# GNN stack kernel: re-basing the loop-carried semaphore waits (SP, Pool, ACT, DVE and PE) so that first-trip waits carry positive thresholds

A Trainium2 kernel in raw Bass, reviewed for correctness before it was run.

## The reference

~~~python
import numpy as np
import jax
import jax.numpy as jnp
def _softmax(x, axis=-1):
    return jax.nn.softmax(x, axis=axis)
def _gelu(x):
    return jax.nn.gelu(x, approximate=True)
def _silu(x):
    return jax.nn.silu(x)
def _sigmoid(x):
    return jax.nn.sigmoid(x)
def _layernorm(x, axis=-1, eps=1e-05):
    m = jnp.mean(x, axis=axis, keepdims=True)
    v = jnp.var(x, axis=axis, keepdims=True)
    return (x - m) / jnp.sqrt(v + eps)
def _scatter_add(tgt, idx, src, axis=0):
    return tgt.at[idx].add(src)
def _segment_sum(src, seg, n):
    return jax.ops.segment_sum(src, seg, n)
kernel_name = 'mk_adj_preln_d4_adj_r2_b9b0d0'
def setup_inputs(seed: int=0):
    np.random.seed(seed)
    _w = jnp.asarray
    def _rec_inputs():
        import jax
        import jax.numpy as jnp
        _gk = jax.random.key(seed)
        x = -0.0005207 + 1.001 * jax.random.normal(jax.random.fold_in(_gk, 1), (8, 1024, 128), jnp.float32)
        _w = (1.0 + jnp.arange(1024, dtype=jnp.float32)) ** (-0.5)
        _w = _w / _w.mean()
        _pij = jnp.clip(0.0078125 * _w[:, None] * _w[None, :], 0.0, 1.0)
        _a = jax.random.uniform(jax.random.fold_in(_gk, 2), (8, 1024, 1024)) < _pij
        adj = _a.astype(jnp.int32)
        return (x, adj)
    x, adj = _rec_inputs()
    def _L0_gnn_setup():
        import jax, jax.numpy as jnp
        import numpy as np
        B, N, DIN, H, D = (16, 512, 128, 4, 32)
        NEG = -9000000000000000.0
        key = jax.random.key(seed)
        k1, k2, k3, k4 = jax.random.split(key, 4)
        x = jax.random.normal(k1, (B, N, DIN), jnp.float32)
        adj = jax.random.randint(k2, (B, N, N), 0, 2, jnp.int32)
        W = jax.random.normal(k3, (DIN, H * D), jnp.float32) * np.float32(1.0 / np.sqrt(DIN))
        b = jnp.zeros((H * D,), jnp.float32)
        a = jax.random.normal(k4, (2 * D, 1), jnp.float32) * np.float32(0.1)
        return {'x': x, 'adj': adj, 'W': W, 'b': b, 'a': a}
    _L0_gnn_all = _L0_gnn_setup()
    _L0_gnn_in = {k: v for k, v in _L0_gnn_all.items() if k in ('W', 'b', 'a')}
    del _L0_gnn_all
    def _L1_gnn_setup():
        import jax, jax.numpy as jnp
        import numpy as np
        BN_EPS = 0.001
        NEG_INF = -1e+30
        def _masked_row_softmax(adjT):
            mask = adjT != 0
            logits = jnp.where(mask, adjT, NEG_INF)
            p = jax.nn.softmax(logits, axis=-1)
            return jnp.where(mask, p, 0.0)
        def _batch_norm(x, gamma, beta):
            mean = jnp.mean(x, axis=(0, 1), keepdims=True)
            var = jnp.var(x, axis=(0, 1), keepdims=True)
            return (x - mean) * jax.lax.rsqrt(var + BN_EPS) * gamma + beta
        key = jax.random.key(seed)
        ks = jax.random.split(key, 4)
        B, N, F = (1, 4096, 128)
        C0, C1 = (128, 128)
        features = jax.random.normal(ks[0], (B, N, F), dtype=jnp.float32)
        adj = jax.random.randint(ks[1], (B, N, N), 0, 2, dtype=jnp.int32)
        kernel_1 = jax.random.normal(ks[2], (F, C0), dtype=jnp.float32) * (1.0 / np.sqrt(F))
        kernel_2 = jax.random.normal(ks[3], (C0, C1), dtype=jnp.float32) * (1.0 / np.sqrt(C0))
        return {'features': features, 'adj': adj, 'kernel_1': kernel_1, 'bias_1': jnp.zeros((C0,), jnp.float32), 'gamma_1': jnp.ones((C0,), jnp.float32), 'beta_1': jnp.zeros((C0,), jnp.float32), 'kernel_2': kernel_2, 'bias_2': jnp.zeros((C1,), jnp.float32), 'gamma_2': jnp.ones((C1,), jnp.float32), 'beta_2': jnp.zeros((C1,), jnp.float32)}
    _L1_gnn_all = _L1_gnn_setup()
    _L1_gnn_in = {k: v for k, v in _L1_gnn_all.items() if k in ('kernel_1', 'bias_1', 'gamma_1', 'beta_1', 'kernel_2', 'bias_2', 'gamma_2', 'beta_2')}
    del _L1_gnn_all
    def _L2_gnn_setup():
        import jax, jax.numpy as jnp
        import numpy as np
        ALPHA = 0.2
        NEG = -9000000000000000.0
        key = jax.random.key(seed)
        ks = jax.random.split(key, 6)
        B, N, F, H, D = (16, 256, 128, 8, 32)
        x = jax.random.normal(ks[0], (B, N, F), dtype=jnp.float32)
        adj = jax.random.randint(ks[1], (B, N, N), 0, 2, dtype=jnp.int32)
        W1 = jax.random.normal(ks[2], (H, F, D), dtype=jnp.float32) * (1.414 * (6.0 / (F + D)) ** 0.5)
        a1 = jax.random.normal(ks[3], (H, 2 * D), dtype=jnp.float32) * 0.2
        W2 = jax.random.normal(ks[4], (H * D, F), dtype=jnp.float32) * (1.414 * (6.0 / (H * D + F)) ** 0.5)
        a2 = jax.random.normal(ks[5], (2 * F,), dtype=jnp.float32) * 0.2
        return {'x': x, 'adj': adj, 'W1': W1, 'a1': a1, 'W2': W2, 'a2': a2}
    _L2_gnn_all = _L2_gnn_setup()
    _L2_gnn_in = {k: v for k, v in _L2_gnn_all.items() if k in ('W1', 'a1', 'W2', 'a2')}
    del _L2_gnn_all
    def _L3_gnn_setup():
        import jax, jax.numpy as jnp
        import numpy as np
        ALPHA = 0.2
        NEG_INF = -1000000000.0
        key = jax.random.key(seed)
        k1, k2, k3, k4 = jax.random.split(key, 4)
        B, N, F_in, F_out = (4, 2048, 128, 128)
        h = jax.random.normal(k1, (B, N, F_in), dtype=jnp.float32)
        adj = jax.random.randint(k2, (B, N, N), 0, 2, dtype=jnp.int32)
        limW = np.sqrt(6.0 / (F_in + F_out))
        W = jax.random.uniform(k3, (F_in, F_out), jnp.float32, -limW, limW)
        lima = np.sqrt(6.0 / (2 * F_out + 1))
        a = jax.random.uniform(k4, (2 * F_out,), jnp.float32, -lima, lima)
        return {'h': h, 'adj': adj, 'W': W, 'a': a}
    _L3_gnn_all = _L3_gnn_setup()
    _L3_gnn_in = {k: v for k, v in _L3_gnn_all.items() if k in ('W', 'a')}
    del _L3_gnn_all
    return {'x': x, 'adj': adj, 'L0_gnn_W': _L0_gnn_in['W'], 'L0_gnn_b': _L0_gnn_in['b'], 'L0_gnn_a': _L0_gnn_in['a'], 'L1_gnn_kernel_1': _L1_gnn_in['kernel_1'], 'L1_gnn_bias_1': _L1_gnn_in['bias_1'], 'L1_gnn_gamma_1': _L1_gnn_in['gamma_1'], 'L1_gnn_beta_1': _L1_gnn_in['beta_1'], 'L1_gnn_kernel_2': _L1_gnn_in['kernel_2'], 'L1_gnn_bias_2': _L1_gnn_in['bias_2'], 'L1_gnn_gamma_2': _L1_gnn_in['gamma_2'], 'L1_gnn_beta_2': _L1_gnn_in['beta_2'], 'L2_gnn_W1': _L2_gnn_in['W1'], 'L2_gnn_a1': _L2_gnn_in['a1'], 'L2_gnn_W2': _L2_gnn_in['W2'], 'L2_gnn_a2': _L2_gnn_in['a2'], 'L3_gnn_W': _L3_gnn_in['W'], 'L3_gnn_a': _L3_gnn_in['a']}
def reference(x, adj, L0_gnn_W, L0_gnn_b, L0_gnn_a, L1_gnn_kernel_1, L1_gnn_bias_1, L1_gnn_gamma_1, L1_gnn_beta_1, L1_gnn_kernel_2, L1_gnn_bias_2, L1_gnn_gamma_2, L1_gnn_beta_2, L2_gnn_W1, L2_gnn_a1, L2_gnn_W2, L2_gnn_a2, L3_gnn_W, L3_gnn_a):
    import jax
    import jax.numpy as jnp
    def _L0_gnn_ref(x, adj, W, b, a):
        import jax, jax.numpy as jnp
        import numpy as np
        B, N, DIN, H, D = (16, 512, 128, 4, 32)
        NEG = -9000000000000000.0
        Bb, Nn, _ = x.shape
        h = (x @ W + b).reshape(Bb, Nn, H, D)
        a_i, a_j = (a[:D, 0], a[D:, 0])
        e_i = jnp.einsum('bnhd,d->bnh', h, a_i)
        e_j = jnp.einsum('bnhd,d->bnh', h, a_j)
        e = e_i[:, :, None, :] + e_j[:, None, :, :]
        e = jnp.where(e > 0, e, 0.2 * e)
        e = jnp.where(adj[..., None] > 0, e, NEG)
        attn = jax.nn.softmax(e, axis=2)
        out = jnp.einsum('bijh,bjhd->bihd', attn, h)
        return out.reshape(Bb, Nn, H * D)
    def _L1_gnn_ref(features, adj, kernel_1, bias_1, gamma_1, beta_1, kernel_2, bias_2, gamma_2, beta_2):
        import jax, jax.numpy as jnp
        import numpy as np
        BN_EPS = 0.001
        NEG_INF = -1e+30
        def _masked_row_softmax(adjT):
            mask = adjT != 0
            logits = jnp.where(mask, adjT, NEG_INF)
            p = jax.nn.softmax(logits, axis=-1)
            return jnp.where(mask, p, 0.0)
        def _batch_norm(x, gamma, beta):
            mean = jnp.mean(x, axis=(0, 1), keepdims=True)
            var = jnp.var(x, axis=(0, 1), keepdims=True)
            return (x - mean) * jax.lax.rsqrt(var + BN_EPS) * gamma + beta
        adjT = jnp.transpose(adj.astype(jnp.float32), (0, 2, 1))
        w = _masked_row_softmax(adjT)
        region = jnp.matmul(w, features)
        region = jnp.matmul(region, kernel_1) + bias_1
        region = _batch_norm(region, gamma_1, beta_1)
        people = jnp.matmul(jnp.transpose(w, (0, 2, 1)), region)
        people = jnp.matmul(people, kernel_2) + bias_2
        people = _batch_norm(people, gamma_2, beta_2)
        return people
    def _L2_gnn_ref(x, adj, W1, a1, W2, a2):
        import jax, jax.numpy as jnp
        import numpy as np
        ALPHA = 0.2
        NEG = -9000000000000000.0
        mask = adj > 0
        h = jnp.einsum('bnf,hfd->bhnd', x, W1)
        D = h.shape[-1]
        f1 = jnp.einsum('bhnd,hd->bhn', h, a1[:, :D])
        f2 = jnp.einsum('bhnd,hd->bhn', h, a1[:, D:])
        e = jax.nn.leaky_relu(f1[..., :, None] + f2[..., None, :], ALPHA)
        e = jnp.where(mask[:, None, :, :], e, NEG)
        att = jax.nn.softmax(e, axis=-1)
        hp = jnp.einsum('bhij,bhjd->bhid', att, h)
        hp = jax.nn.elu(hp)
        B, H, N, Dh = hp.shape
        xc = hp.transpose(0, 2, 1, 3).reshape(B, N, H * Dh)
        h2 = jnp.einsum('bnk,kc->bnc', xc, W2)
        C = h2.shape[-1]
        g1 = jnp.einsum('bnc,c->bn', h2, a2[:C])
        g2 = jnp.einsum('bnc,c->bn', h2, a2[C:])
        e2 = jax.nn.leaky_relu(g1[:, :, None] + g2[:, None, :], ALPHA)
        e2 = jnp.where(mask, e2, NEG)
        att2 = jax.nn.softmax(e2, axis=-1)
        hp2 = jnp.einsum('bij,bjc->bic', att2, h2)
        return jax.nn.elu(hp2) + x
    def _L3_gnn_ref(h, adj, W, a):
        import jax, jax.numpy as jnp
        import numpy as np
        ALPHA = 0.2
        NEG_INF = -1000000000.0
        F_out = W.shape[1]
        Wh = jnp.einsum('bnf,fo->bno', h, W)
        a_i, a_j = (a[:F_out], a[F_out:])
        si = Wh @ a_i
        sj = Wh @ a_j
        e = si[:, :, None] + sj[:, None, :]
        e = jnp.where(e > 0, e, ALPHA * e)
        e = jnp.where(adj > 0, e, NEG_INF)
        attention = jax.nn.softmax(e, axis=-1)
        h_prime = jnp.einsum('bij,bjo->bio', attention, Wh)
        return jax.nn.elu(h_prime)
    h = jnp.maximum(_layernorm(x, axis=-1), 0.0)
    x = x + _L0_gnn_ref(h, adj, L0_gnn_W, L0_gnn_b, L0_gnn_a)
    h = jnp.maximum(_layernorm(x, axis=-1), 0.0)
    x = x + _L1_gnn_ref(h, adj, L1_gnn_kernel_1, L1_gnn_bias_1, L1_gnn_gamma_1, L1_gnn_beta_1, L1_gnn_kernel_2, L1_gnn_bias_2, L1_gnn_gamma_2, L1_gnn_beta_2)
    h = jnp.maximum(_layernorm(x, axis=-1), 0.0)
    x = x + _L2_gnn_ref(h, adj, L2_gnn_W1, L2_gnn_a1, L2_gnn_W2, L2_gnn_a2)
    h = jnp.maximum(_layernorm(x, axis=-1), 0.0)
    x = x + _L3_gnn_ref(h, adj, L3_gnn_W, L3_gnn_a)
    return x
_drawn_inputs = setup_inputs
def setup_inputs(seed=0):
    import zlib
    import numpy as np
    out = dict(_drawn_inputs(seed))
    spreads = {'L0_gnn_b': (0.0, 0.1),
     'L1_gnn_bias_1': (0.0, 0.8),
     'L1_gnn_gamma_1': (1.0, 0.2),
     'L1_gnn_beta_1': (0.0, 0.1),
     'L1_gnn_bias_2': (0.0, 0.8),
     'L1_gnn_gamma_2': (1.0, 0.2),
     'L1_gnn_beta_2': (0.0, 0.1)}
    factors = {'L3_gnn_a': 3.032}
    for name, (base, spread) in spreads.items():
        noise = np.random.default_rng([zlib.crc32(name.encode()), seed]).standard_normal(out[name].shape)
        drawn = base * np.exp(spread * noise) if base else spread * noise
        out[name] = jnp.asarray(drawn.astype(out[name].dtype))
    for name, factor in factors.items():
        out[name] = (out[name] * factor).astype(out[name].dtype)
    return out
~~~

## The kernel before

This version passed the check below.

Parts that the change does not touch are left out, as marked.

~~~python
from contextlib import ExitStack
import concourse.bass as bass
from concourse import mybir
ALU = mybir.AluOpType
ACT = mybir.ActivationFunctionType
AX = mybir.AxisListType
F32 = mybir.dt.float32
BF16 = mybir.dt.bfloat16
I32 = mybir.dt.int32
U8 = mybir.dt.uint8
P = 128
BANK = 512
LN_EPS = 1e-5
BN_EPS = 1e-3
SLOPE = 0.2
LIFT = 60.0
BIG = float(2 ** 60)
NT = 8
NG = 4
def gnn_stack(nc, x, adj, L0_W, L0_b, L0_a, k1, bias1, gamma1, beta1, k2, bias2, gamma2, beta2,
              W1, a1, W2, a2, L3_W, L3_a, out):
    B, N, F = x.shape
    NTL = N // P
    HALVES = N // BANK
    EDGES = [0, 3, 6, 8]
    assert F == P and NTL == 8 and HALVES == 2
    class Layer:
        def __init__(self, name, H, D, K, act_tiles):
            self.name, self.H, self.D, self.K = name, H, D, K
            self.W = D + 1
            self.HD, self.NC = H * D, H * D + 2 * H
            self.wide = H == 1
            self.act_tiles = act_tiles
            self.s = {}
        def turn(self, b):
            return b + 0 if self is LA else 3 * b + (B + LAYERS.index(self) - 1)
        def norm_turn(self, b):
            return 2 * b if self is LA else 2 * b + (2 * B + (self is LD))
        def elu_turn(self, b):
            return 3 * b + (LAYERS.index(self) - 1)
    TA = (0, 1, 3, 4, 6, 7)
    LA = Layer("l0", 4, L0_W.shape[1] // 4, 1, TA)
    LB = Layer("l2a", W1.shape[0], W1.shape[2], 1, TA)
    LC = Layer("l2b", 1, W2.shape[1], W2.shape[0] // P, ())
    LD = Layer("l3", 1, L3_W.shape[1], 1, ())
    LAYERS = [LA, LB, LC, LD]
    HM, HWM = LB.H, LB.H * LB.W
    x_t = x.rearrange("b (t p) f -> b p t f", p=P)
    out_t = out.rearrange("b (t p) f -> b p t f", p=P)
    x1_dram = nc.dram_tensor("x1_scratch", (B, P, NTL, F), F32, kind="Internal").ap()
    y1_dram = nc.dram_tensor("y1_scratch", (B, P, N), F32, kind="Internal").ap()
    y2_dram = nc.dram_tensor("y2_scratch", (B, P, N), F32, kind="Internal").ap()
    with ExitStack() as ctx:
        def sb(name, shape, dt=F32):
            return ctx.enter_context(nc.sbuf_tensor(name, shape, dt))
        def sem(name):
            return ctx.enter_context(nc.semaphore(name))
# ... lines 58 to 60 left out
        T = sb("T", [P, NT, N], BF16)
        G = sb("G", [P, NG, N], BF16)
# ... lines 63 to 85 left out
        wcat = {L: sb(f"wcat_{L.name}", [P, L.K, L.NC]) for L in LAYERS}
        bcat = sb("bcat", [P, LA.NC])
        k1s, k2s = sb("k1s", [P, P]), sb("k2s", [P, P])
        cols = sb("cols", [P, 8])
# ... lines 90 to 102 left out
        bb = sb("bb", [P, 2, HM, NTL])
        u = sb("u", [P, NTL * LD.W])
        Fr = u[:, 0:N]
        den = sb("den", [P, 2, NTL])
        ps = ctx.enter_context(nc.psum_tensor("ps", [P, 8, BANK], F32))
        atmp = u[:, 0:512]
        abc = {LA: Xf[:, 1, 0:64], LB: Xf[:, 0, 0:512], LC: Xr[:, 0, 0:256], LD: Xr[:, 1, 0:256]}
        shared = {n: sem(n) for n in (
            "proj_ps", "f", "hf", "frow_ps", "mean_ps", "mean", "fhi", "mx", "diag", "fr1", "fmid", "flo",
            "m2_ps", "m2", "g2", "c0", "c1", "expo", "xf", "xhi", "xr", "xmid", "xlo", "fin", "emin", "eexp", "elu")}
        norm = {n: sem(f"ln_{n}") for n in ("stats", "moments", "nmr1", "pow", "rstd", "xn")}
        for L in LAYERS:
            own = ("hT_ps", "hinT", "f1bc", "f1", "t", "t_used", "cmb", "done")
            L.s.update(shared)
            L.s.update({n: sem(f"{L.name}_{n}") for n in own + (("u",) if L.wide else ("ms_ps", "ms", "g", "cmb_free"))})
        q = {n: sem(f"p_{n}") for n in (
            "w_in", "sp_waits", "cst", "wprod", "wred", "adj_in0", "adj_in1", "adj_cvt", "mT_ps", "mT", "m8", "deg0", "deg", "x_in",
            "x1_out", "hi", "r1", "mid", "lo", "reg_ps", "reg",
            "regT_ps", "regT", "y1_ps", "y1", "y1s", "y1_out", "bag0", "bpow0", "bs0", "bt0", "bag1", "bpow1", "bs1",
            "bt1", "y1_in", "z", "G_ps", "Gf", "Ghi", "Gr", "Gmid", "Glo", "mB", "y2_ps", "y2", "y2s", "y2_out",
            "y2_in", "x1_in", "yn", "ynT_ps", "x2", "mC", "out", "emp")}
        block = ctx.enter_context(nc.Block())
# ... lines 125 to 134 left out
        def ones_before(L, t):
            return sum(1 for a in L.act_tiles if a < t)
        @block.sync
        def _(sp):
            for dst, src in (
                (wcat[LA][:, 0, 0:LA.HD], L0_W), (k1s[:, :], k1), (k2s[:, :], k2),
                (wcat[LB][:, 0, 0:LB.HD].rearrange("p (h d) -> p h d", h=LB.H), W1.rearrange("h f d -> f h d")),
                (wcat[LC][:, :, 0:LC.HD], W2.rearrange("(k p) n -> p k n", p=P)),
                (wcat[LD][:, 0, 0:LD.HD], L3_W),
                (bcat[:, 0:LA.HD], L0_b.rearrange("(a n) -> a n", a=1).to_broadcast((P, LA.HD))),
                (abc[LA], L0_a.rearrange("n a -> a n").to_broadcast((P, 64))),
                (abc[LB], a1.rearrange("(a h) n -> a (h n)", a=1).to_broadcast((P, 512))),
                (abc[LC], a2.rearrange("(a n) -> a n", a=1).to_broadcast((P, 256))),
                (abc[LD], L3_a.rearrange("(a n) -> a n", a=1).to_broadcast((P, 256))),
                *((cols[:, n:n + 1], v.rearrange("(p a) -> p a", a=1))
                  for n, v in enumerate((bias1, gamma1, beta1, bias2, gamma2, beta2))),
            ):
                sp.dma_start(dst, src).then_inc(q["w_in"], 16)
            def wait(s, value):
                sp.wait_ge(s, value)
                sp.sem_inc(q["sp_waits"], 1)
            with sp.Fori(0, B) as b:
                wait(LA.s["done"], b)
                sp.dma_start(xc[:, :, :], x_t[b]).then_inc(q["x_in"], 16)
                for t in range(NTL):
                    if t >= 2:
                        wait(q["adj_cvt"], b * NTL + (t - 1))
                    sp.dma_start(stage[:, t % 2, :], adj[b, t * P:(t + 1) * P, :]).then_inc(q[f"adj_in{t % 2}"], 16)
                wait(LA.s["done"], b + 1)
                sp.dma_start(x1_dram[b], xc[:, :, :]).then_inc(q["x1_out"], 16)
                wait(q["y1"], 2 * b + 2)
                sp.dma_start(y1_dram[b], yb).then_inc(q["y1_out"], 16)
                wait(q["y1_out"], b * 16 + 16)
                wait(q["x1_out"], b * 16 + 16)
                wait(q["y1s"], 2 * b + 2)
            with sp.Fori(0, B) as b:
                sp.dma_start(yb, y1_dram[b]).then_inc(q["y1_in"], 16)
                wait(q["y2"], 2 * b + 2)
                sp.dma_start(y2_dram[b], yb).then_inc(q["y2_out"], 16)
                wait(q["y2_out"], b * 16 + 16)
                wait(q["y2s"], 2 * b + 2)
            with sp.Fori(0, B) as b:
                wait(q["out"], b * 16)
                sp.dma_start(yb, y2_dram[b]).then_inc(q["y2_in"], 16)
                sp.dma_start(xc[:, :, :], x1_dram[b]).then_inc(q["x1_in"], 16)
                wait(LD.s["done"], b + 1)
                sp.dma_start(out_t[b], xc[:, :, :]).then_inc(q["out"], 16)
            sp.wait_ge(q["out"], B * 16)
        def pool_rstd(pool, turn):
            s, b = norm, turn
            pool.wait_ge(s["moments"], b * NTL + NTL)
            nc.gpsimd.tensor_tensor(vpe[:, :], mv[:, :, 1], lneps[:, :], ALU.add).then_inc(s["nmr1"], 1)
            nc.gpsimd.tensor_scalar(nm[:, :], mv[:, :, 0], -1.0, None, ALU.mult).then_inc(s["nmr1"], 1)
            pool.wait_ge(s["nmr1"], 2 * b + 2)
            nc.gpsimd.tensor_tensor(rstd[:, :], vpe[:, :], mhalf[:, :], ALU.pow).then_inc(s["pow"], 1)
            pool.wait_ge(s["pow"], b + 1)
            nc.gpsimd.tensor_tensor(nmr[:, :], nm[:, :], rstd[:, :], ALU.mult).then_inc(s["rstd"], 1)
        def pool_parts(pool, b, L):
            for t in range(NTL):
                pool.wait_ge(L.s["xhi"], L.turn(b) * NTL + (t + 1))
                if t >= 2:
                    pool.wait_ge(L.s["xlo"], L.turn(b) * NTL + (t - 1))
                nc.gpsimd.tensor_tensor(xt_view(Xr, L, t), xt_view(Xf, L, t), xp_view(L)[:, t, 0], ALU.subtract)\
                    .then_inc(L.s["xr"], 1)
        @block.gpsimd
        def _(pool):
# ... lines 201 to 210 left out
                               pattern=[[-1, P]], channel_multiplier=1).then_inc(q["cst"], 1)
            for k in range(3):
                pool.affine_select(out=sel[:, :, :], in_=sel[:, :, :], compare_op=ALU.not_equal, fill=1.0,
                                   base=-32 * k, pattern=[[-1, HM + 1], [0, P]], channel_multiplier=1)\
                    .then_inc(q["cst"], 1)
                pool.wait_ge(q["cst"], 10 + k)
            pool.tensor_copy(identB[:, :], identF[:, :]).then_inc(q["cst"], 1)
            with pool.Fori(0, B) as b:
                for t in range(NTL):
                    pool.wait_ge(q["mT"], b * NTL + (t + 1))
                    pool.tensor_copy(mask8[:, b, t, :], mask[:, t, :]).then_inc(q["m8"], 1)
                pool_rstd(pool, 2 * b)
                pool_parts(pool, b, LA)
                pool_rstd(pool, 2 * b + 1)
            for n in range(2):
                if n == 1:
                    with pool.Fori(0, B) as b:
                        pool.wait_ge(q["y2_ps"], 2 * b)
                        for t in range(NTL):
                            pool.tensor_copy(mask[:, t, :], mask8[:, b, t, :]).then_inc(q["mB"], 1)
                pool.wait_ge(q[f"bag{n}"], 2)
                pool.tensor_tensor(bsc[:, n, 1:2], bsc[:, n, 0:1], mhalf[:, 0:1], ALU.pow)\
                    .then_inc(q[f"bpow{n}"], 1)
            with pool.Fori(0, B) as b:
                pool.wait_ge(LD.s["done"], b)
                for t in range(NTL):
                    pool.tensor_copy(mask[:, t, :], mask8[:, b, t, :]).then_inc(q["mC"], 1)
                pool_rstd(pool, 2 * b + 2 * B)
                pool_parts(pool, b, LB)
                pool_parts(pool, b, LC)
                pool_rstd(pool, 2 * b + (2 * B + 1))
                pool_parts(pool, b, LD)
        def act_setup(act, b, L):
            s, W2H = L.s, 2 * L.H
            for k in range(L.K):
                for h in range(HALVES):
                    act.wait_ge(s["hT_ps"], b * (L.K * HALVES) + (k * HALVES + h + 1))
                    nc.scalar.activation(hinT[:, k * N + h * BANK:k * N + (h + 1) * BANK], ps[:, k * HALVES + h, :],
                                         ACT.Copy if L is LC else ACT.Relu).then_inc(s["hinT"], 1)
            act.wait_ge(s["frow_ps"], HALVES * L.turn(b) + HALVES)
            nc.scalar.activation(Fp[0:W2H, :].rearrange("p (a n) -> p a n", a=2), ps[0:W2H, 6:8, :], ACT.Copy)\
                .then_inc(s["fhi"], 1)
            act.wait_ge(s["fr1"], L.turn(b) + 1)
            nc.scalar.activation(Fm[0:W2H, :], Fr[0:W2H, :], ACT.Copy).then_inc(s["fmid"], 1)
            nc.scalar.activation(Fp[32:32 + W2H, :], Fr[0:W2H, :], ACT.Copy).then_inc(s["fmid"], 1)
            act.wait_ge(s["mean_ps"], L.turn(b) + 1)
            nc.scalar.activation(meanb[:, 0:L.H * L.W], ps[:, 1, 0:L.H * L.W], ACT.Copy).then_inc(s["mean"], 1)
            act.wait_ge(s["g2"], L.turn(b) + 1)
            nc.scalar.activation(bb[:, 0, 0:L.H, :], g2[:, 0:L.H, :], ACT.Exp, bias=cols[:, 6:7]).then_inc(s["expo"], 1)
            nc.scalar.activation(bb[:, 1, 0:L.H, :], g2[:, 0:L.H, :], ACT.Exp, scale=SLOPE).then_inc(s["expo"], 1)
            act.wait_ge(s["c1"], L.turn(b) + 1)
            nc.scalar.activation(crow[:, 0:L.H, :], cpos[:, 0:L.H, :], ACT.Exp, scale=SLOPE - 1.0,
                                 bias=cols[:, 6:7]).then_inc(s["expo"], 1)
            for t in range(NTL):
                act.wait_ge(s["xf"], L.turn(b) * NTL + (t + 1))
                nc.scalar.activation(xp_view(L)[:, t, 0], xt_view(Xf, L, t), ACT.Copy).then_inc(s["xhi"], 1)
                act.wait_ge(s["xr"], L.turn(b) * NTL + (t + 1))
                nc.scalar.activation(xp_view(L)[:, t, 1], xt_view(Xr, L, t), ACT.Copy).then_inc(s["xmid"], 1)
        def act_f1(act, b, L, hp, k):
            s = L.s
            act.wait_ge(s["f1bc"], b * (L.H + (not L.wide)) + hp * 2 + (k + 1))
            if not L.wide:
                act.wait_ge(s["t"], (b * L.H + hp * 2 + k) * NTL)
            nc.scalar.activation(F1[:, k, :].rearrange("p (a n) -> p a n", a=2), ps[:, 2 * k:2 * k + 2, :], ACT.Copy)\
                .then_inc(s["f1"], 1)
            act.wait_ge(s["f1"], b * L.H + hp * 2 + (k + 1))
        def act_heads(act, b, L):
            s, na = L.s, len(L.act_tiles)
            for it in range(NTL):
                act.wait_ge(s["ms_ps"], b * NTL + (it + 1))
                nc.scalar.activation(ms_view(L)[:, it], ps[:, 6 + it % 2, 0:L.H * L.W].rearrange(
                    "p (h w) -> p h w", h=L.H), ACT.Copy).then_inc(s["ms"], 1)
            with act.Fori(0, L.H // 2) as hp:
                for k in range(2):
                    h = hp * 2 + k
                    act_f1(act, b, L, hp, k)
                    for n, jt in enumerate(L.act_tiles):
                        c = k * na + n
                        back = (c - NG) % (2 * na)
                        act.wait_ge(s["t"], (b * L.H + hp * 2) * NTL + (
                            NTL + (back // na) * NTL + L.act_tiles[back % na] + 1 - (2 * NTL if c < NG else 0)))
                        nc.scalar.activation(G[:, c % NG, :].rearrange("p (a n) -> p a n", a=2),
                                             F1[:, k, :].rearrange("p (a n) -> p a n", a=2), ACT.Relu, scale=-BIG,
                                             bias=nbf2[:, h, jt:jt + 1]).then_inc(s["g"], 1)
        def act_elu(act, b, L):
            act.wait_ge(L.s["emin"], L.elu_turn(b) + 1)
            nc.scalar.activation(hf[:, 0:NTL * L.HD], hf[:, 0:NTL * L.HD], ACT.Exp).then_inc(L.s["eexp"], 1)
        @block.scalar
        def _(act):
            act.wait_ge(q["cst"], 13)
            with act.Fori(0, B) as b:
                for t in range(NTL):
                    act.wait_ge(q[f"adj_in{t % 2}"], b * (8 * NTL) + (16 * (t // 2) + 16))
                    nc.scalar.activation(adj_nat[:, t, :], stage[:, t % 2, :], ACT.Copy,
                                         accum_out=outdeg[:, t:t + 1]).then_inc(q["adj_cvt"], 1)
                for t in range(NTL):
                    act.wait_ge(q["mT_ps"], b * NTL + (t + 1))
                    nc.scalar.activation(mask[:, t, :], ps[:, t % 4, :].bitcast(BF16), ACT.Copy,
                                         accum_out=indeg[:, t:t + 1]).then_inc(q["mT"], 1)
                act_setup(act, b, LA)
                act_heads(act, b, LA)
                act.wait_ge(norm["xn"], (2 * b + 1) * NTL + NTL)
                nc.scalar.activation(parts[:, :, 0, :], xn[:, :, :], ACT.Relu).then_inc(q["hi"], 1)
# ... lines 314 to 329 left out
            with act.Fori(0, B) as b:
# ... lines 331 to 343 left out
                for h in range(HALVES):
                    act.wait_ge(q["y2_ps"], 2 * b + (h + 1))
                    nc.scalar.activation(yb[:, h * BANK:(h + 1) * BANK], ps[:, h, :], ACT.Identity,
                                         bias=cols[:, 3:4]).then_inc(q["y2"], 1)
            act.wait_ge(q["bt1"], 1)
            with act.Fori(0, B) as b:
# ... lines 350 to 357 left out
                act_elu(act, b, LC)
                act_setup(act, b, LD)
                act_f1(act, b, LD, 0, 0)
                act_elu(act, b, LD)
        def dve_norm(dve, turn):
            s, b = norm, turn
# ... lines 364 to 373 left out
        def dve_setup(dve, b, L):
# ... lines 375 to 377 left out
            for t in range(NTL):
                dve.wait_ge(s["proj_ps"], L.turn(b) * NTL + (t + 1))
                pj = ps[:, 2 + t % 4, :]
                src = pj[:, 0:L.HD].rearrange("p (h d) -> p h d", h=H)
                if L is LA:
                    nc.vector.tensor_tensor(ff[:, 0:H2, t], pj[:, L.HD:L.NC], bcat[:, L.HD:L.NC], ALU.add)\
                        .then_inc(s["f"], 1)
                    nc.vector.tensor_tensor(hv[:, t, :, 0:L.D], src,
                                            bcat[:, 0:L.HD].rearrange("p (h d) -> p h d", h=H), ALU.add)\
                        .then_inc(s["hf"], 1)
                else:
                    nc.vector.tensor_copy(ff[:, 0:H2, t], pj[:, L.HD:L.NC]).then_inc(s["f"], 1)
                    nc.vector.tensor_copy(hv[:, t, :, 0:L.D], src).then_inc(s["hf"], 1)
# ... lines 391 to 413 left out
            for t in range(NTL + 2):
# ... lines 415 to 422 left out
                if t >= 2:
                    dve.wait_ge(s["xmid"], L.turn(b) * NTL + (t - 1))
                    nc.vector.tensor_tensor(xp_view(L)[:, t - 2, 2], xt_view(Xr, L, t), xp_view(L)[:, t - 2, 1],
                                            ALU.subtract).then_inc(s["xlo"], 1)
        def dve_divide(dve, b, L, h, src, rows, step, ndone):
            s = L.s
            n = rows.stop - rows.start
            nc.vector.tensor_tensor(den[:, 0, rows], src[:, :, L.D], empty[:, rows], ALU.add).then_inc(s["cmb"], 1)
            dve.wait_ge(s["cmb"], step + ndone + 1)
            nc.vector.reciprocal(den[:, 1, rows], den[:, 0, rows]).then_inc(s["cmb"], 1)
            dve.wait_ge(s["cmb"], step + ndone + 2)
            nc.vector.tensor_tensor(o_view(L)[:, rows, h, :], src[:, :, 0:L.D],
                                    den[:, 1, rows].unsqueeze(2).to_broadcast((P, n, L.D)), ALU.mult)\
                .then_inc(s["cmb"], 1)
        def dve_combine(dve, b, L, hp, k):
            s, h = L.s, hp * 2 + k
            head = b * L.H + hp * 2 + k
            step = head * 6
            dve.wait_ge(s["t_used"], head * NTL + (NT + NTL))
            dve.wait_ge(s["ms"], b * NTL + NTL)
            acc = ps[:, 4 + 2 * k:6 + 2 * k, 0:4 * 2 * L.W].rearrange("p a (t c w) -> p a t c w", c=2, w=L.W)
            uv = u[:, 0:NTL * L.W].rearrange("p (a t w) -> p a t w", a=2, w=L.W)
            ut = u[:, 0:NTL * L.W].rearrange("p (t w) -> p t w", w=L.W)
            dve.wait_ge(s["cmb"], step)
            for a in range(2):
                nc.vector.tensor_tensor(uv[:, a], ms_view(L)[:, 4 * a:4 * a + 4, h, :], acc[:, a, :, 1, :],
                                        ALU.subtract).then_inc(s["cmb"], 1)
            dve.wait_ge(s["cmb"], step + 2)
            nc.vector.tensor_tensor(ut, ut, crow[:, h, :].unsqueeze(2).to_broadcast((P, NTL, L.W)), ALU.mult)\
                .then_inc(s["cmb"], 1)
            dve.wait_ge(s["cmb"], step + 3)
            nc.vector.tensor_tensor(uv, uv, acc[:, :, :, 0, :], ALU.add).then_inc(s["cmb_free"], 1)
            dve.wait_ge(s["cmb_free"], head + 3)
            dve_divide(dve, b, L, h, ut, slice(0, NTL), step, 3)
        def dve_thresholds(dve, b, L, hp, k):
            s, na, h = L.s, len(L.act_tiles), hp * 2 + k
            head = b * L.H + hp * 2 + k
            dve.wait_ge(s["f1"], head + 1)
            for jt in range(NTL):
                dve.wait_ge(s["t_used"], head * NTL + (jt + 1))
                if jt in L.act_tiles:
                    n = ones_before(L, jt)
                    dve.wait_ge(s["g"], head * na + (n + 1))
                    nc.vector.tensor_tensor(T[:, jt % NT, :], mask[:, jt, :], G[:, (k * na + n) % NG, :], ALU.is_gt)\
                        .then_inc(s["t"], 1)
                else:
                    nc.vector.scalar_tensor_tensor(
                        out=T[:, jt % NT, :].rearrange("p (a n) -> p a n", a=2), in0=F1[:, k, :].rearrange("p (a n) -> p a n", a=2),
                        scalar=nf2[:, h, jt:jt + 1], in1=mask[:, jt, :].rearrange("p (a n) -> p a n", a=2),
                        op0=ALU.is_gt, op1=ALU.mult).then_inc(s["t"], 1)
        def dve_heads(dve, b, L):
            s = L.s
            dve_thresholds(dve, b, L, 0, 0)
            def two_heads(hp, last):
                dve_thresholds(dve, b, L, hp, 1)
                dve_combine(dve, b, L, hp, 0)
                if not last:
                    dve_thresholds(dve, b, L, hp + 1, 0)
                dve_combine(dve, b, L, hp, 1)
            with dve.Fori(0, L.H // 2 - 1) as hp:
                two_heads(hp, False)
            two_heads(L.H // 2 - 1, True)
        def dve_wide(dve, b, L):
            s = L.s
            dve.wait_ge(s["f1"], b + 1)
            dve.wait_ge(s["flo"], L.turn(b) + 1)
            for jt in range(NTL):
                dve.wait_ge(s["t_used"], b * NTL + (jt + 1))
                nc.vector.scalar_tensor_tensor(
                    out=T[:, jt % NT, :].rearrange("p (a n) -> p a n", a=2), in0=F1[:, 0, :].rearrange("p (a n) -> p a n", a=2),
                    scalar=nf2[:, 0, jt:jt + 1], in1=mask[:, jt, :].rearrange("p (a n) -> p a n", a=2),
                    op0=ALU.is_gt, op1=ALU.mult).then_inc(s["t"], 1)
                dve.wait_ge(s["t"], b * NTL + (jt + 1))
                nc.vector.tensor_tensor(G[:, jt % NG, :], mask[:, jt, :], T[:, jt % NT, :], ALU.subtract)\
                    .then_inc(s["u"], 1)
            dve.wait_ge(s["t_used"], b * NTL + (NG + NTL))
            ut = u[:, :].rearrange("p (t w) -> p t w", w=L.W)
            step = b * 9
            for g in range(len(EDGES) - 1):
                lo, hi = EDGES[g], EDGES[g + 1]
                n = hi - lo
                av = ps[:, 5 + g, 0:n * L.W].rearrange("p (t w) -> p t w", w=L.W)
                nc.vector.tensor_tensor(ut[:, lo:hi], av, crow[:, 0, lo:hi].unsqueeze(2).to_broadcast((P, n, L.W)),
                                        ALU.mult).then_inc(s["cmb"], 1)
            dve.wait_ge(s["cmb"], step + 3)
            for g in range(len(EDGES) - 1):
                lo, hi = EDGES[g], EDGES[g + 1]
                av = ps[:, 2 + g, 0:(hi - lo) * L.W].rearrange("p (t w) -> p t w", w=L.W)
                nc.vector.tensor_tensor(ut[:, lo:hi], ut[:, lo:hi], av, ALU.add).then_inc(s["cmb"], 1)
            dve.wait_ge(s["cmb"], step + 6)
            dve_divide(dve, b, L, 0, ut, slice(0, NTL), step, 6)
        def dve_mean(dve, b, L):
            s = L.s
            cm = 6 * L.H if not L.wide else 9
            dve.wait_ge(s["cmb"], b * cm + cm)
            dve.wait_ge(s["mean"], L.turn(b) + 1)
            mvw = meanb[:, 0:L.H * L.W].rearrange("p (h w) -> p h w", w=L.W)[:, :, 0:L.D]
            for t in range(NTL):
                nc.vector.scalar_tensor_tensor(out=o_view(L)[:, t], in0=mvw, scalar=empty[:, t:t + 1],
                                               in1=o_view(L)[:, t], op0=ALU.mult, op1=ALU.add).then_inc(s["fin"], 1)
            dve.wait_ge(s["fin"], L.turn(b) * NTL + NTL)
        def dve_elu(dve, b, L):
            s, n = L.s, NTL * L.HD
            nc.vector.tensor_scalar(hf[:, 0:n], o[:, 0:n], 0.0, None, ALU.min).then_inc(s["emin"], 1)
            dve.wait_ge(s["eexp"], L.elu_turn(b) + 1)
            nc.vector.scalar_tensor_tensor(out=o[:, 0:n], in0=o[:, 0:n], scalar=0.0, in1=hf[:, 0:n],
                                           op0=ALU.max, op1=ALU.add).then_inc(s["elu"], 1)
        @block.vector
        def _(dve):
            wr = [0, 0]
            for L in LAYERS:
                if not L.wide:
                    dve.sem_inc(L.s["t"], NTL)
                    dve.sem_inc(L.s["cmb_free"], 2)
                dve.sem_inc(L.s["t_used"], NG if L.wide else NT)
            dve.wait_ge(q["w_in"], 17 * 16)
            def fold(dst, w, vec, H, D, n):
                av = atmp[:, 0:H * D].rearrange("p (h d) -> p h d", h=H)
                nc.vector.tensor_tensor(av, w, vec, ALU.mult).then_inc(q["wprod"], 1)
                wr[0] += 1
                dve.wait_ge(q["wprod"], wr[0])
                nc.vector.tensor_reduce(dst, av, axis=AX.X, op=ALU.add).then_inc(q["wred"], 1)
                wr[1] += 1
                dve.wait_ge(q["wred"], wr[1])
            for L in LAYERS:
                if L is LB:
                    av = abc[L].rearrange("p (h c d) -> p h c d", c=2, d=L.D)
                    vec = [av[:, :, c, :] for c in range(2)]
                else:
                    av = abc[L].rearrange("p (a c d) -> p a c d", a=1, c=2)
                    vec = [av[:, :, c, :].to_broadcast((P, L.H, L.D)) for c in range(2)]
                for c in range(2):
                    at = slice(L.HD + c * L.H, L.HD + (c + 1) * L.H)
                    for kk in range(L.K):
                        fold(wcat[L][:, kk, at], wcat[L][:, kk, 0:L.HD].rearrange("p (h d) -> p h d", h=L.H),
                             vec[c], L.H, L.D, 0)
                    if L is LA:
                        fold(bcat[:, at], bcat[:, 0:L.HD].rearrange("p (h d) -> p h d", h=L.H), vec[c], L.H, L.D, 0)
            dve.wait_ge(q["cst"], 13)
# ... lines 562 to 575 left out
            with dve.Fori(0, B) as b:
                dve.wait_ge(q["x_in"], b * 16 + 16)
                dve_norm(dve, 2 * b)
                dve_setup(dve, b, LA)
                dve.wait_ge(q["mT"], b * NTL + NTL)
                nc.vector.tensor_scalar(empty[:, :], outdeg[:, :], 0.0, None, ALU.is_equal).then_inc(q["deg0"], 1)
# ... lines 582 to 586 left out
                nc.vector.tensor_copy(rin_all[:, b, :], rin[:, :]).then_inc(q["deg"], 1)
                dve_heads(dve, b, LA)
                dve_mean(dve, b, LA)
                nc.vector.tensor_tensor(xc[:, :, :], xc[:, :, :], o[:, 0:N].rearrange("p (t f) -> p t f", f=F), ALU.add)\
                    .then_inc(LA.s["done"], 1)
                dve.wait_ge(LA.s["done"], b + 1)
                dve_norm(dve, 2 * b + 1)
                dve.wait_ge(q["hi"], b + 1)
# ... lines 595 to 604 left out
            with dve.Fori(0, B) as b:
# ... lines 606 to 610 left out
                for h in range(HALVES):
                    dve.wait_ge(q["y2"], 2 * b + (h + 1))
                    nc.vector.bn_stats(bst[1][:, b * HALVES + h, :], yb[:, h * BANK:(h + 1) * BANK])\
                        .then_inc(q["y2s"], 1)
            batchnorm(1)
            with dve.Fori(0, B) as b:
# ... lines 617 to 631 left out
                dve.wait_ge(LB.s["elu"], LB.elu_turn(b) + 1)
                nc.vector.tensor_scalar(o[:, :], o[:, :], -1.0, None, ALU.add).then_inc(LB.s["done"], 1)
                dve_setup(dve, b, LC)
                dve_wide(dve, b, LC)
# ... lines 636 to 639 left out
                nc.vector.scalar_tensor_tensor(out=ov, in0=ov, scalar=-1.0, in1=xc[:, :, :], op0=ALU.add,
                                               op1=ALU.add).then_inc(LC.s["done"], 1)
                dve.wait_ge(LC.s["done"], 2 * b + 1)
                nc.vector.scalar_tensor_tensor(out=xc[:, :, :], in0=xn[:, :, :], scalar=0.0, in1=ov, op0=ALU.max,
                                               op1=ALU.add).then_inc(LC.s["done"], 1)
                dve.wait_ge(LC.s["done"], 2 * b + 2)
                dve_norm(dve, 2 * b + (2 * B + 1))
                dve_setup(dve, b, LD)
                dve_wide(dve, b, LD)
                dve_mean(dve, b, LD)
                dve_elu(dve, b, LD)
                dve.wait_ge(LD.s["elu"], LD.elu_turn(b) + 1)
                nc.vector.scalar_tensor_tensor(out=xc[:, :, :], in0=ov, scalar=-1.0, in1=xc[:, :, :], op0=ALU.add,
                                               op1=ALU.add).then_inc(LD.s["done"], 1)
        def pe_setup(pe, b, L):
            s, H2 = L.s, 2 * L.H
            for k in range(L.K):
                for t in range(NTL):
                    if L is LC:
                        if k == 0 and t == 0:
                            pe.wait_ge(LB.s["done"], b + 1)
                        src = o[:, :].rearrange("p (t k f) -> p t k f", k=L.K, f=P)[:, t, k, :]
                    else:
                        pe.wait_ge(norm["xn"], L.norm_turn(b) * NTL + (t + 1))
                        src = xn[:, t, :]
# ... lines 665 to 667 left out
            for t in range(NTL):
                pe.wait_ge(s["hinT"], b * (L.K * HALVES) + (L.K * HALVES if L.K > 1 else t // 4 + 1))
                if t >= 4:
                    pe.wait_ge(s["f"], L.turn(b) * NTL + (t - 3))
# ... lines 672 to 694 left out
        def pe_heads(pe, b, L):
# ... lines 696 to 701 left out
                    if it == 0:
                        pe.wait_ge(s["xlo"], L.turn(b) * NTL + (jt + 1))
                    for part in range(3):
                        mm = nc.tensor.matmul(ps[:, 6 + it % 2, 0:L.H * L.W], mask[:, jt, it * P:(it + 1) * P],
                                              xv[:, jt, part, :, 1, :], start=(jt == 0 and part == 0),
                                              stop=(jt == NTL - 1 and part == 2))
                mm.then_inc(s["ms_ps"], 1)
            pe.wait_ge(s["mean"], L.turn(b) + 1)
            pe.wait_ge(s["m2"], L.turn(b) + 1)
            pe.wait_ge(s["flo"], L.turn(b) + 1)
            pe.wait_ge(s["ms"], b * NTL + NTL)
            pe_bcast(pe, b, L, 0, 0)
            with pe.Fori(0, L.H // 2) as hp:
                for k in range(2):
                    head = b * L.H + hp * 2 + k
                    pe.wait_ge(s["cmb_free"], head + 1)
                    for jt in range(NTL):
                        pe.wait_ge(s["t"], head * NTL + (NTL + jt + 1))
                        for it in range(NTL):
                            for part in range(3):
                                mm = nc.tensor.matmul(
                                    ps[:, 4 + 2 * k + it // 4, (it % 4) * 2 * L.W:(it % 4 + 1) * 2 * L.W],
                                    T[:, jt % NT, it * P:(it + 1) * P], xv[:, jt, part, hp * 2 + k],
                                    start=(jt == 0 and it % 4 == 0 and part == 0),
                                    stop=(jt == NTL - 1 and it % 4 == 3 and part == 2), skip_group_check=True)
                        mm.then_inc(s["t_used"], 1)
                        if jt == 0:
                            pe_bcast(pe, b, L, hp * 2 + (k + 1), 2 - 2 * k)
        def pe_wide(pe, b, L):
            s = L.s
            xv = xp_view(L)
            for n in ("mean", "m2", "flo"):
                pe.wait_ge(s[n], L.turn(b) + 1)
            pe_bcast(pe, b, L, 0, 0)
            for jt in range(NTL):
                pe.wait_ge(s["xlo"], L.turn(b) * NTL + (jt + 1))
                for c, (tile, slots, key, bank) in enumerate(((T, NT, "t", 2), (G, NG, "u", 5))):
                    pe.wait_ge(s[key], b * NTL + (jt + 1))
                    for g in range(len(EDGES) - 1):
# ... lines 741 to 750 left out
        def _(pe):
            pe.wait_ge(q["cst"], 13)
            pe.wait_ge(q["wred"], 12)
            with pe.Fori(0, B) as b:
# ... lines 755 to 762 left out
                pe.wait_ge(q["mT"], b * NTL + NTL)
                pe_setup(pe, b, LA)
                pe_heads(pe, b, LA)
                pe.wait_ge(q["lo"], b + 1)
                for rt in range(NTL):
# ... lines 768 to 776 left out
                    pe.wait_ge(q["reg"], b * NTL + (t + 1))
                    tr = nc.tensor.transpose(ps[:, t // 4, (t % 4) * P:(t % 4 + 1) * P], xn[:, t, :], identF[:, :])
                    if t % 4 == 3:
                        tr.then_inc(q["regT_ps"], 1)
                for h in range(HALVES):
                    pe.wait_ge(q["regT"], 2 * b + (h + 1))
                    nc.tensor.matmul(ps[:, 2 + h, :], k1s[:, :], hinT[:, h * BANK:(h + 1) * BANK],
                                     start=True, stop=True).then_inc(q["y1_ps"], 1)
            with pe.Fori(0, B) as b:
                pe.wait_ge(q["z"], b + 1)
                for t in range(NTL):
                    mm = nc.tensor.matmul(ps[:, 4 + t // 4, (t % 4) * P:(t % 4 + 1) * P], hinT[:, t * P:(t + 1) * P],
                                          k2s[:, :], start=True, stop=True)
                    if t % 4 == 3:
                        mm.then_inc(q["G_ps"], 1)
                pe.wait_ge(q["Glo"], b + 1)
                pe.wait_ge(q["mB"], b * NTL + NTL)
                pe.wait_ge(q["y2"], 2 * b)
                for h in range(HALVES):
                    for t in range(NTL):
                        for part in range(3):
                            mm = nc.tensor.matmul(ps[:, h, :], parts[:, t, part, :],
                                                  mask[:, t, h * BANK:(h + 1) * BANK],
                                                  start=(t == 0 and part == 0), stop=(t == NTL - 1 and part == 2))
                    mm.then_inc(q["y2_ps"], 1)
            with pe.Fori(0, B) as b:
                pe.wait_ge(q["yn"], b + 1)
                for t in range(NTL):
                    tr = nc.tensor.transpose(ps[:, t // 4, (t % 4) * P:(t % 4 + 1) * P],
                                             scratch[:, t * P:(t + 1) * P], identF[:, :])
                    if t % 4 == 3:
                        tr.then_inc(q["ynT_ps"], 1)
                pe_setup(pe, b, LB)
                pe.wait_ge(q["mC"], b * NTL + NTL)
                pe_heads(pe, b, LB)
                pe_setup(pe, b, LC)
                pe_wide(pe, b, LC)
                pe_setup(pe, b, LD)
                pe_wide(pe, b, LD)
_INS = ['x', 'adj', 'L0_gnn_W', 'L0_gnn_b', 'L0_gnn_a', 'L1_gnn_kernel_1', 'L1_gnn_bias_1', 'L1_gnn_gamma_1',
        'L1_gnn_beta_1', 'L1_gnn_kernel_2', 'L1_gnn_bias_2', 'L1_gnn_gamma_2', 'L1_gnn_beta_2', 'L2_gnn_W1',
        'L2_gnn_a1', 'L2_gnn_W2', 'L2_gnn_a2', 'L3_gnn_W', 'L3_gnn_a']
def kernel(**inputs):
# ... lines 820 to 825 left out
    for name in _INS:
        a = _np.ascontiguousarray(inputs[name])
        arrays[f"in_{name}"] = a
        args.append(nc.dram_tensor(f"in_{name}", a.shape, _mybir.dt.from_np(a.dtype), kind="ExternalInput").ap())
    x = inputs["x"]
    o = nc.dram_tensor("out", tuple(x.shape), _mybir.dt.float32, kind="ExternalOutput").ap()
# ... lines 832 to 835 left out
~~~

## The change

The kernel runs four graph layers in hand-synchronised loops over the batch. This version removes waits whose threshold is zero on the first trip. Loop-carried guards move from the head or middle of a trip to its tail with the threshold raised by one trip, or are dropped where an earlier wait already covers them. The per-layer semaphores `t` and `cmb` are primed higher instead, and each threshold on them rises by the same amount, so the ordering between engines stays as it was.

~~~diff
--- before.py
+++ after.py
@@ -153,9 +153,8 @@
             def wait(s, value):
                 sp.wait_ge(s, value)
                 sp.sem_inc(q["sp_waits"], 1)
             with sp.Fori(0, B) as b:
-                wait(LA.s["done"], b)
                 sp.dma_start(xc[:, :, :], x_t[b]).then_inc(q["x_in"], 16)
                 for t in range(NTL):
                     if t >= 2:
                         wait(q["adj_cvt"], b * NTL + (t - 1))
@@ -173,14 +172,13 @@
                 sp.dma_start(y2_dram[b], yb).then_inc(q["y2_out"], 16)
                 wait(q["y2_out"], b * 16 + 16)
                 wait(q["y2s"], 2 * b + 2)
             with sp.Fori(0, B) as b:
-                wait(q["out"], b * 16)
                 sp.dma_start(yb, y2_dram[b]).then_inc(q["y2_in"], 16)
                 sp.dma_start(xc[:, :, :], x1_dram[b]).then_inc(q["x1_in"], 16)
                 wait(LD.s["done"], b + 1)
                 sp.dma_start(out_t[b], xc[:, :, :]).then_inc(q["out"], 16)
-            sp.wait_ge(q["out"], B * 16)
+                wait(q["out"], b * 16 + 16)
         def pool_rstd(pool, turn):
             s, b = norm, turn
             pool.wait_ge(s["moments"], b * NTL + NTL)
             nc.gpsimd.tensor_tensor(vpe[:, :], mv[:, :, 1], lneps[:, :], ALU.add).then_inc(s["nmr1"], 1)
@@ -224,23 +222,23 @@
                 pool_rstd(pool, 2 * b + 1)
             for n in range(2):
                 if n == 1:
                     with pool.Fori(0, B) as b:
-                        pool.wait_ge(q["y2_ps"], 2 * b)
                         for t in range(NTL):
                             pool.tensor_copy(mask[:, t, :], mask8[:, b, t, :]).then_inc(q["mB"], 1)
+                        pool.wait_ge(q["y2_ps"], 2 * b + 2)
                 pool.wait_ge(q[f"bag{n}"], 2)
                 pool.tensor_tensor(bsc[:, n, 1:2], bsc[:, n, 0:1], mhalf[:, 0:1], ALU.pow)\
                     .then_inc(q[f"bpow{n}"], 1)
             with pool.Fori(0, B) as b:
-                pool.wait_ge(LD.s["done"], b)
                 for t in range(NTL):
                     pool.tensor_copy(mask[:, t, :], mask8[:, b, t, :]).then_inc(q["mC"], 1)
                 pool_rstd(pool, 2 * b + 2 * B)
                 pool_parts(pool, b, LB)
                 pool_parts(pool, b, LC)
                 pool_rstd(pool, 2 * b + (2 * B + 1))
                 pool_parts(pool, b, LD)
+                pool.wait_ge(LD.s["done"], b + 1)
         def act_setup(act, b, L):
             s, W2H = L.s, 2 * L.H
             for k in range(L.K):
                 for h in range(HALVES):
@@ -269,9 +267,9 @@
         def act_f1(act, b, L, hp, k):
             s = L.s
             act.wait_ge(s["f1bc"], b * (L.H + (not L.wide)) + hp * 2 + (k + 1))
             if not L.wide:
-                act.wait_ge(s["t"], (b * L.H + hp * 2 + k) * NTL)
+                act.wait_ge(s["t"], (b * L.H + hp * 2 + k) * NTL + NTL)
             nc.scalar.activation(F1[:, k, :].rearrange("p (a n) -> p a n", a=2), ps[:, 2 * k:2 * k + 2, :], ACT.Copy)\
                 .then_inc(s["f1"], 1)
             act.wait_ge(s["f1"], b * L.H + hp * 2 + (k + 1))
         def act_heads(act, b, L):
@@ -287,9 +285,9 @@
                     for n, jt in enumerate(L.act_tiles):
                         c = k * na + n
                         back = (c - NG) % (2 * na)
                         act.wait_ge(s["t"], (b * L.H + hp * 2) * NTL + (
-                            NTL + (back // na) * NTL + L.act_tiles[back % na] + 1 - (2 * NTL if c < NG else 0)))
+                            2 * NTL + (back // na) * NTL + L.act_tiles[back % na] + 1 - (2 * NTL if c < NG else 0)))
                         nc.scalar.activation(G[:, c % NG, :].rearrange("p (a n) -> p a n", a=2),
                                              F1[:, k, :].rearrange("p (a n) -> p a n", a=2), ACT.Relu, scale=-BIG,
                                              bias=nbf2[:, h, jt:jt + 1]).then_inc(s["g"], 1)
         def act_elu(act, b, L):
@@ -436,9 +434,9 @@
                 .then_inc(s["cmb"], 1)
         def dve_combine(dve, b, L, hp, k):
             s, h = L.s, hp * 2 + k
             head = b * L.H + hp * 2 + k
-            step = head * 6
+            step = head * 6 + 1
             dve.wait_ge(s["t_used"], head * NTL + (NT + NTL))
             dve.wait_ge(s["ms"], b * NTL + NTL)
             acc = ps[:, 4 + 2 * k:6 + 2 * k, 0:4 * 2 * L.W].rearrange("p a (t c w) -> p a t c w", c=2, w=L.W)
             uv = u[:, 0:NTL * L.W].rearrange("p (a t w) -> p a t w", a=2, w=L.W)
@@ -496,9 +494,9 @@
                 nc.vector.tensor_tensor(G[:, jt % NG, :], mask[:, jt, :], T[:, jt % NT, :], ALU.subtract)\
                     .then_inc(s["u"], 1)
             dve.wait_ge(s["t_used"], b * NTL + (NG + NTL))
             ut = u[:, :].rearrange("p (t w) -> p t w", w=L.W)
-            step = b * 9
+            step = b * 9 + 1
             for g in range(len(EDGES) - 1):
                 lo, hi = EDGES[g], EDGES[g + 1]
                 n = hi - lo
                 av = ps[:, 5 + g, 0:n * L.W].rearrange("p (t w) -> p t w", w=L.W)
@@ -513,9 +511,9 @@
             dve_divide(dve, b, L, 0, ut, slice(0, NTL), step, 6)
         def dve_mean(dve, b, L):
             s = L.s
             cm = 6 * L.H if not L.wide else 9
-            dve.wait_ge(s["cmb"], b * cm + cm)
+            dve.wait_ge(s["cmb"], b * cm + (cm + 1))
             dve.wait_ge(s["mean"], L.turn(b) + 1)
             mvw = meanb[:, 0:L.H * L.W].rearrange("p (h w) -> p h w", w=L.W)[:, :, 0:L.D]
             for t in range(NTL):
                 nc.vector.scalar_tensor_tensor(out=o_view(L)[:, t], in0=mvw, scalar=empty[:, t:t + 1],
@@ -531,10 +529,11 @@
         def _(dve):
             wr = [0, 0]
             for L in LAYERS:
                 if not L.wide:
-                    dve.sem_inc(L.s["t"], NTL)
+                    dve.sem_inc(L.s["t"], 2 * NTL)
                     dve.sem_inc(L.s["cmb_free"], 2)
+                dve.sem_inc(L.s["cmb"], 1)
                 dve.sem_inc(L.s["t_used"], NG if L.wide else NT)
             dve.wait_ge(q["w_in"], 17 * 16)
             def fold(dst, w, vec, H, D, n):
                 av = atmp[:, 0:H * D].rearrange("p (h d) -> p h d", h=H)
@@ -715,9 +714,9 @@
                 for k in range(2):
                     head = b * L.H + hp * 2 + k
                     pe.wait_ge(s["cmb_free"], head + 1)
                     for jt in range(NTL):
-                        pe.wait_ge(s["t"], head * NTL + (NTL + jt + 1))
+                        pe.wait_ge(s["t"], head * NTL + (2 * NTL + jt + 1))
                         for it in range(NTL):
                             for part in range(3):
                                 mm = nc.tensor.matmul(
                                     ps[:, 4 + 2 * k + it // 4, (it % 4) * 2 * L.W:(it % 4 + 1) * 2 * L.W],
@@ -790,16 +789,16 @@
                     if t % 4 == 3:
                         mm.then_inc(q["G_ps"], 1)
                 pe.wait_ge(q["Glo"], b + 1)
                 pe.wait_ge(q["mB"], b * NTL + NTL)
-                pe.wait_ge(q["y2"], 2 * b)
                 for h in range(HALVES):
                     for t in range(NTL):
                         for part in range(3):
                             mm = nc.tensor.matmul(ps[:, h, :], parts[:, t, part, :],
                                                   mask[:, t, h * BANK:(h + 1) * BANK],
                                                   start=(t == 0 and part == 0), stop=(t == NTL - 1 and part == 2))
                     mm.then_inc(q["y2_ps"], 1)
+                pe.wait_ge(q["y2"], 2 * b + 2)
             with pe.Fori(0, B) as b:
                 pe.wait_ge(q["yn"], b + 1)
                 for t in range(NTL):
                     tr = nc.tensor.transpose(ps[:, t // 4, (t % 4) * P:(t % 4 + 1) * P],
~~~

## The check

The check is the build for the chip, then a run in the instruction-level simulator with its race detector on. The run must end, and the outputs must be finite and agree with the reference within bounds. The ways it can end:

A. it passes
B. a data race: two accesses to the same memory (SBUF, PSUM or DRAM) that nothing orders, a PSUM bank conflict among them
C. a semaphore race: a wait that different increments can meet, or an increment or clear that is not ordered with a wait and can change what the wait sees
D. deadlock or hang: instructions wait on each other for ever, whether the build finds the cycle, the simulator stops, or the run times out
E. NaN or inf turns up in an output or on the way
F. wrong values: finite, but they differ from the reference by more than the check allows
G. a read of memory that was never written or still holds another tile's data, or an access out of bounds
H. the build refuses the kernel: no space, an operand or instruction that the hardware rules do not allow, or a check of the builder such as low-precision accumulation
I. the chip stops the program with an error

## The review, before the run

The data path is unchanged, so the review is about which orderings survive and whether every count still matches.

**`t` on the two multi-head layers (least trust).** Priming goes from 8 to 16, so every waiter must move by 8.
- `act_f1` moves to `(head)*NTL + NTL`. Head 0 needs 8 and head 1 needs 16, both met by the priming. Head 2 needs 24, which is head 0's eight thresholds. `F1[:, k]` is last read by head-2, so this is correct.
- `act_heads`, hp=0, c=0..3: `back` is 8..11, tiles 3, 4, 6, 7. The threshold is 16+8+tile+1-16 = 12, 13, 15, 16, all at most 16.
- c=4 has `back` 0 and needs 17, the first T of head 0, which reads `G` slot 0.
- hp=1, c=0 needs 16+12 = 28 = 16+8+4, which is head 1 tile 3, the user c=8 of slot 0. Correct.
- `pe_heads` waits `head*NTL + (2*NTL + jt + 1)`; head 0, jt 0 needs 17. Correct.
- `dve_wide` and `pe_wide` keep unprimed counts, and the priming stays under `if not L.wide`. `t` is in `own`, so layers do not share it.

`pe_bcast` is not shown. It needs no `t` wait of its own. Inside the head loop it runs after PE has waited on the current head's first T, and DVE made that T after `f1` reached head+1. The earlier ACT reads of the target bank are therefore finished.

**`cmb`.** All four layers are primed by 1.
- `dve_combine` adds 2 + 1 + 3 = 6 per head; the add in between goes to `cmb_free`. `step = head*6 + 1` makes the first wait 1, and `dve_divide` inherits the shift.
- `dve_wide` adds 3 + 3 + 3 = 9 per trip; `b*9 + 1 + 3` is the priming plus three products.
- `dve_mean` waits `b*cm + (cm + 1)` with cm 24, 48 or 9, which is the exact total.
- The sequencer increment precedes every DVE instruction, as `t_used` priming already does. `cmb_free` and `t_used` are untouched.

**SP loop 1.** The dropped `wait(LA.s["done"], b)` is covered by the previous trip's `wait(LA.s["done"], b + 1)`. That wait also orders `stage` reuse through ACT's conversions, `mT` and DVE. `xc` reuse is still held by the `x1_out`, `y1` and `y1s` waits at the tail.

**SP loop 3.** `wait(q["out"], b * 16 + 16)` at the tail equals the old head wait of the next trip. On the last trip it replaces the final wait on `B * 16`. `yb` and `xc` are not reloaded before the store has landed.

**Pool, `mask` refill in loop 2.** The tail wait `y2_ps >= 2*b + 2` equals the old next-head wait. PE reaches that count from `z`, `Glo` and this trip's `mB`, none of which needs Pool's next trip. The extra wait after the last trip is met at 16. Trip 0 is ordered after loop 1 by `bag0`.

**Pool, loop 3.** The tail wait on `LD.s["done"]` at b+1 equals the old head wait. DVE's last `done` needs nothing of Pool after `pool_parts` for LD, which Pool issues before the wait. Trip 0 follows `bag1`.

**PE loop 2.** Banks 0 and 1 are rewritten by the next trip's matmuls after ACT has read them. The tail wait `y2 >= 2*b + 2` holds PE until both halves are read. It now also stands before the next trip's `G` matmuls, which wait on ACT's `z` anyway. ACT's `y2` needs only this trip's `y2_ps`, so no cycle forms. `parts` reuse still follows `G_ps`, issued after the previous trip's matmuls in PE order.

**Other points.** Nothing shown waits on `sp_waits`. Thresholds stay affine in the loop registers, with only constants changed. No buffer, shape, dtype, matmul flag or arithmetic operation changes, so numerics, initialised reads and PSUM grouping are as in the version that passed.

The remaining doubt is an unshown wait on `t` or `cmb` left at its old threshold. Such a wait would be early and would show as a race. The visible dependencies require none.

Chances: A 0.91, B 0.03, C 0.02, D 0.02, E 0.002, F 0.008, G 0.002, H 0.007, I 0.001.

Forecast: A

## The result

The version passed the check.

## Which parts matter

Each of these was run through the same check:

- the change without its part at lines 182 to 235 (from `sp.wait_ge(q["out"], B * 16)`) of the kernel before: passed the check
- the change without its part at lines 517 to 537 (from `dve.wait_ge(s["cmb"], b * cm + cm)`) of the kernel before: deadlocked ("DeadlockException: Deadlock detected! / simulate(): machine quiescent with 8 timeline(s) still parked — deadlock: /   core 0 I-148: parked on SemWait { wait: SyncWait { sync_type: semaphore, id: 140, ant_name: Some("l0_done"), wait_mode: sem_ge_reg, wait_value: None, wait_reg: Some("SP_tmp_145") }, receive_overhead_ns: 0 }")
- the change without its part at lines 719 to 802 (from `pe.wait_ge(s["t"], head * NTL + (NTL + jt + 1))`) of the kernel before: produced NaN or inf ("NonfiniteError: T has 27 nan elements, 0.164794921875%")

## Why

The change moves every shown count on `cmb`, and on the `t` of the two multi-head layers, by a fixed amount and re-places some loop guards. It holds because each primed amount matches the shift in every wait shown on that semaphore, and because each moved guard still stands before the access it protects.

**`t`, the PE reader.** Priming is `dve.sem_inc(L.s["t"], 2 * NTL)`, which is 16. PE waits `head * NTL + (2 * NTL + jt + 1)`, so head 0, jt 0 needs 17, the first T that DVE makes. The run without the part at lines 719 to 802 put the old threshold back. Head 0 then needs 9 to 16, all met by priming, so PE reads `T` before DVE has made it. That run stopped with "T has 27 nan elements, 0.164794921875%". The share means 16384 elements, one 128 by 128 stationary block. The other half of that part, the `y2` guard on PE, only returns to its old place, so the failure comes from `pe_heads`.

**`t`, the ACT waits.** `act_heads` for c=0 needs 2*8 + 8 + 3 + 1 - 16 = 12, met by 16. For c=4 it needs 17, the T that last read `G` slot 0. `act_f1` needs 8 and 16 for the first two heads.

The run without the part at lines 517 to 537 kept these waits but primed `t` with 8 and `cmb` with nothing. On ACT, `act_f1` passes at 8, and the next wait on `t` is for c=0 at 12. On DVE, `dve_thresholds` for head 0 passes `f1` and `t_used`, then at jt=0, which is in `TA`, waits `g` for 1. That `g` comes from ACT's c=0, and the only increments of `t` beyond 8 come from DVE at or after that point. ACT waits for DVE and DVE waits for ACT. The report names SP parked on `l0_done`, which is downstream of this cycle. DVE never gets as far as `dve_combine`, whose wait for `cmb` 1 could not have been met either.

**`cmb`.** `dve.sem_inc(L.s["cmb"], 1)` covers all four layers. `step = head * 6 + 1`, `step = b * 9 + 1` and `b * cm + (cm + 1)` move by the same 1. Forgetting one of them, for example `dve_mean`, would release that wait one instruction early. That slip was not run alone.

**Moved guards.** In SP loop 1, `wait(LA.s["done"], b + 1)` in one trip is what the removed head wait asked for in the next. In Pool loop 2, `y2_ps` at `2 * b + 2` comes after this trip's `mB` and before the next refill of `mask`. In PE loop 2, `y2` at `2 * b + 2` keeps the next trip off banks 0 and 1 until ACT has read them.

**What is not settled.** Going by its line numbers, the run without the part at lines 182 to 235 had no per-trip wait on `out`, neither at the head nor at the tail, only the final `sp.wait_ge(q["out"], B * 16)`. It passed. So this check does not need that wait between the store from `xc` and the next load into it. Whether the simulator orders the two DMAs on SP's queue, or does not look there, is not shown. The same run kept Pool's head waits on `y2_ps` and `LD.s["done"]`, so either placement of the first passes this check, and the head wait of the second adds nothing to its tail.

Why only 27 elements were NaN, and not the whole block, is open too. No other part of the change was left out in a run.

## On a chip

No chip run is shown, so behaviour there is open. The Trainium skill, "DMA: Bandwidth & Descriptors", says that sharing a queue does not order two DMAs fully, and that the full completion count does. The wait on `out` at the end of each SP trip is therefore worth keeping for a chip, although the check also passed without it.

## The review in hindsight

The forecast was right. The step that decided it was putting real numbers into the multi-head waits on `t` after the priming moved to 16: `pe_heads` at 17, `act_heads` c=0 at 12, c=4 at 17, and hp=1 c=0 at 28 against its reader. Two of the runs with a part left out failed at just these waits.

One flaw is real. The review's last paragraph states that an unshown wait left at its old threshold "would be early and would show as a race". The run that kept the old PE threshold was early, but the check stopped on NaN in `T`, not on a race report. That paragraph names only the early direction, although the review's numbers for `act_f1` and `act_heads` did check that the priming meets the first waits. With the waits raised and the priming left behind, the result is a deadlock, as the other failing run showed.

On SP loop 3 the review says correctly that `yb` and `xc` are not reloaded before the store has landed. It does not ask whether the check depends on that wait, and the run without it passed.

## What to carry to other kernels

When a semaphore's priming changes, list every wait on it in every engine and move each by the same amount. Raised waits with the old priming deadlocked here, and one old wait under the new priming let PE read `T` before it was made. When a deadlock report names one parked engine, work back from it to the engines that wait on each other. A pass with a guard left out does not show that the guard is idle on a chip: for two DMAs over the same bytes, keep the wait on the full completion count.
